# A change to a kernel

A Trainium2 kernel in raw Bass. Each change is traced through the code before it is run; then its result is given, and at the end why.

## The inputs

From the reference program:

~~~python
kernel_name = 'mk_seq_postln_d2_jaxref_r8_23d393'
~~~

The reference program's inputs, by name, type and shape:

~~~text
L0_attn_x: float32 [8, 512, 128]
L0_attn_Wqkv: float32 [128, 384]
L0_attn_Wproj: float32 [128, 128]
L0_ffn_ln_g: float32 [128]
L0_ffn_ln_b: float32 [128]
L0_ffn_Wr: float32 [128, 7]
L0_ffn_W1: float32 [7, 128, 512]
L0_ffn_W3: float32 [7, 128, 512]
L0_ffn_W2: float32 [7, 512, 128]
L0_ffn_W1s: float32 [128, 512]
L0_ffn_W3s: float32 [128, 512]
L0_ffn_W2s: float32 [512, 128]
L1_attn_Wq: float32 [128, 128]
L1_attn_Wk: float32 [128, 128]
L1_attn_Wv: float32 [128, 128]
L1_ffn_w1_w: float32 [512, 128]
L1_ffn_w1_s: float32 [512]
L1_ffn_w2_w: float32 [512, 128]
L1_ffn_w2_s: float32 [512]
L1_ffn_h1_w: float32 [512, 512]
L1_ffn_h1_s: float32 [512]
L1_ffn_h2_w: float32 [512, 512]
L1_ffn_h2_s: float32 [512]
L1_ffn_w3_w: float32 [128, 512]
L1_ffn_w3_s: float32 [128]
~~~

## The kernel

This version passes the check below. Parts that the changes do not touch are left out, as marked.

~~~python
import concourse.bass as bass
from concourse import mybir
from collections import namedtuple
from contextlib import ExitStack
F32 = mybir.dt.float32
BF16 = mybir.dt.bfloat16
F32R = mybir.dt.float32r
ALU = mybir.AluOpType
ACT = mybir.ActivationFunctionType
AX = mybir.AxisListType
P = 128
C = 128
B, T = 8, 512
QT = T // P
NT = B * QT
H, D = 16, 8
HG = 4
NG = H // HG
# ... lines 19 to 22 left out
def by_itself(eng, sem):
    eng.sem_inc(sem, 1)
def layernorm_phase(dve, out, src, stats, mv, rs, tmp, sem, n, past, phase, steps=None):
    var, y, half, t = (tmp[:, i, :] for i in range(4))
# ... lines 27 to 45 left out
    elif phase < 5 + 3 * NEWTON:
        k, part = divmod(phase - 5, 3)
        if part == 0:
            dve.tensor_tensor(t, y, y, ALU.mult).then_inc(sem, 1)
        elif part == 1:
# ... lines 51 to 66 left out
    var, y, half, t = (tmp[:, i, :] for i in range(4))
# ... lines 68 to 96 left out
def schedule(causal, wproj):
    PH = 3 if causal else QT
    LOOK = PH + 3
# ... lines 100 to 107 left out
    return PH, LOOK, chunks, seen, halves
RING = 4
LAG = 2
SB, MB = 2, 3
SLOT_ROWS = 8
KEYS = 3 * SLOT_ROWS
SHIFTED = KEYS + 2
PAIRS = ((0, 1), (2, 3))
MAX_ORDER = (2, 3, 0, 1)
def attention(nc, x, x_dram, ident, identb, mask, weights, wproj, tables, select, unit, causal, tag, first=None, ahead=None):
    PH, LOOK, chunks, seen, halves = schedule(causal, wproj)
    G = B * NG
    PHASES = G * PH
# ... lines 121 to 141 stand in the diff
    def turned_maxima(p):
        n, now = divmod(p + 3, PH)
        return n if now == 0 and 0 < n < G else None
# ... lines 145 to 153 stand in the diff
        S_AT[key] = len(S_AT)
    def m_slot(*key):
        M_AT[key] = len(M_AT)
# ... lines 157 to 168 stand in the diff
            m_slot("max", m, k)
    for p in range(LAST):
        for u in range(2):
            if p < PHASES:
                s_slot("exp", p, u)
# ... lines 174 to 182 stand in the diff
            s_slot("mT", turned_maxima(p))
        for k in range(HG):
            if p + LOOK < PHASES:
                m_slot("max", p + LOOK, k)
        for name, k in (("norm", pair_at(p, NORM_AT)),
                        ("proj", batch_at(p, F_PROJ, -1) if wproj is not None else None)):
            if k is not None:
                m_slot(name, k)
    with ExitStack() as ctx:
        def psum(name, shape, dt=F32):
            return ctx.enter_context(nc.psum_tensor(tag + name, shape, dt))
        def sbuf(name, shape, dt=F32):
            return ctx.enter_context(nc.sbuf_tensor(tag + name, shape, dt))
        def sem(name):
            return ctx.enter_context(nc.semaphore(tag + name))
        qst = [sbuf(f"qst{i}", [P, NG, T], F32R) for i in range(2)]
        kst = [sbuf(f"kst{i}", [P, NG, T], F32R) for i in range(2)]
        vst = [sbuf(f"vst{i}", [P, QT, H, VW]) for i in range(2)]
        prob = [sbuf(f"prob{i}", [P, HG, T]) for i in range(RING)]
        xT = sbuf("xT", [C, T])
        raw, rope = sbuf("raw", [C, 2, 2, T]), sbuf("rope", [C, 2, T])
        hi, lo = sbuf("hi", [C, 2, T], F32R), sbuf("lo", [C, 2, T], F32R)
# ... lines 205 to 218 left out
        ps_s = [psum(f"ps_s{i}", [P, 2, T]) for i in range(SB)]
        ps_o = psum("ps_o", [P, T])
        s_filled = sem("filled")
        s_taken = sem("taken")
# ... lines 223 to 234 left out
        s_rsqrt = sem("rsqrt")
# ... lines 236 to 244 left out
        def score_done(p):
            return S_AT["exp", p, 1] + 1
        with nc.Block() as block:
            @block.sync
            def _(sp):
                def max_rows(n):
                    sp.wait_ge(s_taken, S_AT["mT", n] + 1)
                    by_itself(sp, s_passed)
                    r, g = (n // NG) % 2, n % NG
                    for hh in range(HG):
                        row = VW * hh + KEYS
                        sp.dma_start(qst[r][row:row + 2, g, :].bitcast(F32), mrow[n % 2][2 * QT * hh:2 * QT * (hh + 1), :])\
                            .then_inc(s_mst[n % 2], 16)
                if x_dram is not None:
                    for b in range(2, B):
                        sp.dma_start(xb(b), x_dram[b]).then_inc(s_x[b], 16)
                    sp.dma_start(wproj[:, :], first.wproj_dram).then_inc(s_wproj, 16)
                max_rows(0)
                if ahead is not None:
                    ahead(sp)
                for p in range(PHASES):
                    if turned_maxima(p) is not None:
                        max_rows(turned_maxima(p))
# ... lines 268 to 274 stand in the diff
                    return
                eng.wait_ge(s_rope[i], done + step)
                if step == 1:
# ... lines 278 to 284 stand in the diff
                    ins = eng.tensor_tensor(lo[:, i, :], rope[:, i, :], hi[:, i, :].bitcast(F32), ALU.subtract)
                ins.then_inc(s_rope[i], 1)
            @block.gpsimd
            def _(pool):
                def split_max(n):
                    pool.wait_ge(s_mtaken, M_AT["max", n * PH + PH - 1, HG - 1] + 1)
                    if n >= 1:
                        pool.wait_ge(s_filled, S_AT["mT", n - 1] + 1)
# ... lines 293 to 295 left out
                def hide(p):
                    pool.wait_ge(s_taken, score_done(p))
                    by_itself(pool, s_passed)
                    full = prob[p % RING]
                    for j, q0, w, c0 in chunks[p % PH]:
# ... lines 301 to 304 left out
                def residual(b):
                    pool.wait_ge(s_mtaken, M_AT["norm", (b + 1) * NG // 2 - 1] + 1)
                    pool.tensor_tensor(xb(b), xb(b), y[:, :, :], ALU.add).then_inc(s_res, 1)
                def rsqrt(b):
                    pool.wait_ge(s_ln, (b + 1) * (2 * QT))
                    done = 6 * b
                    pool.tensor_scalar(var[:, :], mv[:, :, 1], EPS, None, ALU.add).then_inc(s_rsqrt, 1)
                    pool.wait_ge(s_rsqrt, done + 1)
                    pool.tensor_tensor(guess[:, :], var[:, :], power[:, :], ALU.pow).then_inc(s_rsqrt, 1)
                    pool.wait_ge(s_rsqrt, done + 2)
                    pool.tensor_tensor(work[:, :], guess[:, :], guess[:, :], ALU.mult).then_inc(s_rsqrt, 1)
                    pool.wait_ge(s_rsqrt, done + 3)
                    pool.tensor_tensor(work[:, :], work[:, :], var[:, :], ALU.mult).then_inc(s_rsqrt, 1)
                    pool.wait_ge(s_rsqrt, done + 4)
                    pool.tensor_scalar(work[:, :], work[:, :], -0.5, 1.5, ALU.mult, ALU.add).then_inc(s_rsqrt, 1)
                    pool.wait_ge(s_rsqrt, done + 5)
                    pool.tensor_tensor(rs[:, :], work[:, :], guess[:, :], ALU.mult).then_inc(s_rsqrt, 1)
                def normalise(b, part):
                    pool.wait_ge(s_rsqrt, 6 * (b + 1))
                    for i in range(2 * part, 2 * part + 2):
                        ins = pool.tensor_scalar(xb(b)[:, i, :], xb(b)[:, i, :], mv[:, i, 0:1], rs[:, i:i + 1],
                                                 ALU.subtract, ALU.mult)
                    ins.then_inc(s_scaled, 1)
# ... lines 328 to 340 left out
                for p in range(LAST + 2 * PH):
                    if turned_maxima(p) is not None:
                        split_max(turned_maxima(p))
                    if causal and p < PHASES:
                        hide(p)
                    for step in range(ROPE_STEPS):
                        for i in range(2):
                            b = batch_at(p, F_ROPE[i][step], 2)
                            if b is not None:
# ... lines 350 to 360 stand in the diff
                    return ps_s[S_AT[key] % SB][:, 0, :]
                def filled(*key):
                    act.wait_ge(s_filled, S_AT[key] + 1)
# ... lines 364 to 374 stand in the diff
                    else:
                        act.wait_ge(s_pv, (b - 1) * BATCH)
                    filled("v", b)
                    src = slot("v", b).rearrange("p (t h d) -> p t h d", t=QT, h=H)
                    for r in range(2):
# ... lines 380 to 393 stand in the diff
                        act.wait_ge(s_mst[n % 2], n // 2 * (HG * 16))
                    filled("mT", n)
                    act.activation(mrow[n % 2][:, :], slot("mT", n)[0:2 * HG * QT, 0:P // 2].bitcast(BF16), ACT.Copy)\
                        .then_inc(s_taken, 1)
                def turn_y(b):
                    filled("yT", b)
                    act.activation(yT[:, :], slot("yT", b), ACT.Copy).then_inc(s_taken, 1)
                def exp(p, u):
                    if u == 0 and p >= RING:
                        act.wait_ge(s_pv, p - RING + 1)
                    filled("exp", p, u)
                    w = sum(c[2] for c in chunks[p % PH])
                    h = PAIRS[u][0]
                    act.activation(prob[p % RING][:, h:h + 2, 0:w], ps_s[S_AT["exp", p, u] % SB][:, :, 0:w], ACT.Exp,
                                   scale=float(D) ** -0.5).then_inc(s_taken, 1)
                def evacuate(n):
                    act.wait_ge(s_pv, 2 * (n + 1) * PH)
                    if n >= 1:
                        act.wait_ge(s_mfilled, M_AT["norm", n - 1] + 1)
# ... lines 413 to 426 stand in the diff
                        if p < PHASES:
                            exp(p, u)
                        if job_at(p, u, AT_YT, -1) is not None:
                            turn_y(job_at(p, u, AT_YT, -1))
                        if job_at(p, u, AT_V, 1) is not None:
# ... lines 432 to 440 stand in the diff
                        turn_maxima(turned_maxima(p))
                    if pair_at(p, NORM_AT - 1) is not None:
                        evacuate(pair_at(p, NORM_AT - 1))
            @block.tensor
            def _(pe):
                def slot(*key):
                    n = S_AT[key]
                    if n >= SB:
                        pe.wait_ge(s_taken, n - SB + 1)
                    return ps_s[n % SB]
                def m_tile(*key):
                    n = M_AT[key]
                    if n >= MB:
                        pe.wait_ge(s_mtaken, n - MB + 1)
                    return ps_m[n % MB]
                def turn_x(b):
                    bank = slot("xT", b)
                    if x_dram is not None:
                        pe.wait_ge(s_x[b], 16)
# ... lines 460 to 472 stand in the diff
                    for i in range(QT):
# ... lines 474 to 488 stand in the diff
                    pe.transpose(bank[0:2 * HG * QT, 0, 0:P // 2].bitcast(BF16),
                                 mpart[:, :, :, :].rearrange("p h a i -> p (h a i)"), identb[:, :]).then_inc(s_filled, 1)
                def turn_o(n):
                    tile = m_tile("norm", n)
                    pe.wait_ge(s_oT, n + 1)
                    for i in range(QT):
                        last = pe.transpose(tile[:, P * i:P * i + P], oT[:, P * i:P * i + P], ident[:, :])
                    last.then_inc(s_mfilled, 1)
                def turn_y(b):
                    bank = slot("yT", b)
                    pe.wait_ge(s_mtaken, M_AT["norm", (b + 1) * NG // 2 - 1] + 1)
                    for i in range(QT):
                        last = pe.transpose(bank[:, 0, P * i:P * i + P], y[:, i, :], ident[:, :])
                    last.then_inc(s_filled, 1)
                def out_project(b):
                    tile = m_tile("proj", b)
                    pe.wait_ge(s_taken, S_AT["yT", b] + 1)
                    if b == 0:
                        pe.wait_ge(s_wproj, 16)
                    for i in range(QT):
                        last = pe.matmul(tile[:, P * i:P * i + P], yT[:, P * i:P * i + P], wproj[:, :],
                                         start=True, stop=True)
                    last.then_inc(s_mfilled, 1)
                def maxima(m, k):
                    n, ph = divmod(m, PH)
# ... lines 514 to 521 stand in the diff
                                         kst[r][rows(hh, KEYS), g, 0:w], start=True, stop=True)
                    last.then_inc(s_mfilled, 1)
                def scores(p, u):
                    n, ph = divmod(p, PH)
                    b, g = divmod(n, NG)
                    r = b % 2
                    tile = slot("exp", p, u)
                    if ph == 0 and u == 0:
                        pe.wait_ge(s_mst[n % 2], (n // 2 + 1) * (HG * 16))
                    for v, hh in enumerate(PAIRS[u]):
                        for j, q0, w, c0 in chunks[ph]:
                            last = pe.matmul(tile[:, v, c0:c0 + w], kst[r][rows(hh, SHIFTED), g, P * j:P * j + P],
                                             qst[r][rows(hh, SHIFTED), g, q0:q0 + w], start=True, stop=True)
                    last.then_inc(s_filled, 1)
                def weigh(p, half):
                    n, ph = divmod(p, PH)
                    b, g = divmod(n, NG)
                    if half == 0:
                        if causal:
                            pe.wait_ge(s_masked, p + 1)
                        else:
                            pe.wait_ge(s_taken, score_done(p))
                        if ph == 0 and n % 2 == 0 and n >= 1:
                            pe.wait_ge(s_oT, n // 2)
                    parts = halves[ph][half]
                    for j, q0, w, c0 in parts:
                        for hh in range(HG):
                            last = pe.matmul(ps_o[VW * hh:VW * hh + VW, q0:q0 + w], vst[b % 2][:, j, H // 2 * (g % 2) + HG * (g // 2) + hh, :],
                                             prob[p % RING][:, hh, c0:c0 + w], start=(n % 2 == 0 and ph == 0 and half == 0),
                                             stop=(n % 2 == 1 and ph == PH - 1), skip_group_check=True)
# ... lines 552 to 572 stand in the diff
                    old = p - LAG if 0 <= p - LAG < PHASES else None
                    ahead_max = p + LOOK < PHASES
                    for half in range(2):
                        if live:
                            scores(p, half)
                        if ahead_max:
                            maxima(p + LOOK, 2 * half)
                            maxima(p + LOOK, 2 * half + 1)
                        if old is not None:
                            weigh(old, half)
                        if job_at(p, half, AT_YT, -1) is not None:
                            turn_y(job_at(p, half, AT_YT, -1))
                        if job_at(p, half, AT_V, 1) is not None:
# ... lines 586 to 594 stand in the diff
                        turn_maxima(turned_maxima(p))
                    if pair_at(p, NORM_AT) is not None:
                        turn_o(pair_at(p, NORM_AT))
                    if wproj is not None and batch_at(p, F_PROJ, -1) is not None:
                        out_project(batch_at(p, F_PROJ, -1))
            @block.vector
            def _(dve):
                def m_filled(*key):
                    dve.wait_ge(s_mfilled, M_AT[key] + 1)
                    return ps_m[M_AT[key] % MB]
                def reduce_head(m, k):
                    n, ph = divmod(m, PH)
                    tile = m_filled("max", m, k)
                    if ph == 0 and k == 0 and n >= 2:
                        dve.wait_ge(s_mp, 2 * (n - 1))
                    h = MAX_ORDER[k]
                    for i, w, c0 in seen[ph]:
# ... lines 612 to 618 left out
                def norm(n):
                    b, g = divmod(n, NG // 2)
                    tile = m_filled("norm", n)
                    heads = tile[:, :].rearrange("p (i h r v) -> p i h r v", i=QT, h=HG, r=2)
                    if g == 0 and b >= 1:
                        dve.wait_ge(*((s_filled, S_AT["yT", b - 1] + 1) if wproj is not None else (s_res, b)))
                        by_itself(dve, s_passed)
                    dve.reciprocal(rden[n % 2][:, :, :, :], heads[:, :, :, :, D]).then_inc(s_norm, 1)
                    dve.wait_ge(s_norm, n + 1)
                    for r in range(2):
                        ins = dve.tensor_tensor(y[:, :, (2 * g + r) * HG * D:(2 * g + r + 1) * HG * D]
                                                .rearrange("p i (h d) -> p i h d", h=HG), heads[:, :, :, r, 0:D],
# ... lines 631 to 655 left out
                for p in range(LAST + 2):
                    for half in range(2):
# ... lines 658 to 660 left out
                        if batch_at(p, F_LN, -1) is not None:
                            moments(batch_at(p, F_LN, -1), half)
                    if pair_at(p, NORM_AT) is not None:
                        norm(pair_at(p, NORM_AT))
                    if wproj is not None and batch_at(p, F_PROJ, -1) is not None:
                        residual(batch_at(p, F_PROJ, -1))
# ... lines 667 to 676 left out
ST = E * ET
# ... lines 678 to 681 left out
PAY = 3 + PARTS
# ... lines 683 to 685 left out
def moe_ffn(nc, x, ident, identb, dram, tag="f0"):
    with ExitStack() as ctx:
        def psum(name, shape, dt=F32):
            return ctx.enter_context(nc.psum_tensor(tag + name, shape, dt))
        def sbuf(name, shape, dt=F32):
            return ctx.enter_context(nc.sbuf_tensor(tag + name, shape, dt))
        def sem(name):
            return ctx.enter_context(nc.semaphore(tag + name))
# ... lines 694 to 740 left out
        slot = sbuf("slot", [P, PAY, ST])
# ... lines 742 to 802 left out
        with nc.Block() as block:
            @block.sync
            def _(sp):
                for dst, src in ((ln_g[:, :], dram["ln_g"].rearrange("(c a) -> c a", a=1)),
# ... lines 807 to 809 left out
                    sp.dma_start(dst, src).then_inc(s_w, 16)
# ... lines 811 to 849 left out
            def _(pool):
# ... lines 851 to 860 left out
                for dst, n in ((iota_e, E), (iota_lo, P), (iota_hi, ST), (iota_t, NT)):
                    const(pool.iota(dst[:, :], pattern=[[1, n]], base=0, channel_multiplier=0,
# ... lines 863 to 880 left out
                def weights_low(n, raw, hi, lo):
                    pool.wait_ge(s_whi, n)
                    for i in range(2):
                        ins = pool.tensor_tensor(lo[i][:, :], raw[i][:, :], hi[i][:, :].bitcast(F32), ALU.subtract)
# ... lines 885 to 932 left out
            def _(act):
                act.wait_ge(s_w, 6 * 16)
                def norm(c):
# ... lines 936 to 940 left out
                    for i in range(QT):
                        k = c * QT + i
                        last = act.activation(nrm[r][:, i, :], x[:, k, :], ACT.Identity, scale=rs[:, k:k + 1],
                                              bias=shift[:, k:k + 1])
                    last.then_inc(s_nrm, 1)
                def turned(c):
# ... lines 947 to 950 left out
                    act.activation(stage[c % 2][:, :], ps_t[:, :], ACT.Identity, scale=ln_g[:, 0:1], bias=ln_b[:, 0:1])\
                        .then_inc(s_passed, 1)
                    act.activation(hT_hi[:, c * T:(c + 1) * T], ps_t[:, :], ACT.Identity, scale=ln_g[:, 0:1],
                                   bias=ln_b[:, 0:1]).then_inc(s_hT, 1)
                def logits(c):
                    act.wait_ge(s_lg, c + 1)
                    act.activation(logit[:, c * QT:(c + 1) * QT, :],
                                   (ps_r, ps_r2)[c % 2][:, 0:QT * E].rearrange("p (i e) -> p i e", i=QT), ACT.Copy)\
                        .then_inc(s_lge, 1)
                def unit(u, f, w, both):
# ... lines 961 to 963 left out
                    if both:
                        act.activation(copyb[f % 2][:, 0:w], ps_b[f % 2][:, 0:w], ACT.Copy).then_inc(s_passed, 1)
                    act.activation(gatea[f % 2][:, 0:w], ps_a[f % 2][:, 0:w], ACT.Silu).then_inc(s_gate, 1)
                def shared_out(c, n):
                    act.wait_ge(s_down, n)
                    act.activation(sharedT[:, bass.ds(c * T, T)], ps_y[:, :], ACT.Copy).then_inc(s_y, 1)
                def weights_high(raw, hi):
                    for i in range(2):
                        ins = act.activation(hi[i][:, :], raw[i][:, :], ACT.Copy)
# ... lines 973 to 976 left out
                turned(0)
                turned(1)
# ... lines 979 to 984 left out
                for c in range(2):
                    for f in range(FB):
                        unit(c * FB + f, f, T, True)
                        k = c * FB + f + 2
                        if k < B:
                            turned(k)
# ... lines 991 to 996 left out
                for f in range(FB):
                    unit(2 * FB + f, f, T, True)
# ... lines 999 to 1002 left out
                with act.Fori(3, BEFORE) as c:
                    for f in range(FB):
                        unit(c * FB + f, f, T, True)
# ... lines 1006 to 1008 left out
                for c in range(BEFORE):
                    act.wait_ge(s_sT, c + 1)
                    act.activation(sharedT[:, c * T:(c + 1) * T], (ps_a + ps_b)[c % 4][:, :], ACT.Copy).then_inc(s_row, 1)
                def rows(e, r):
# ... lines 1013 to 1015 left out
                    act.activation(xeT[r][:, :], ps_t[:, 0:SLOTS], ACT.Identity, scale=ln_g[:, 0:1],
                                   bias=ln_b[:, 0:1]).then_inc(s_passed, 1)
                    act.activation(xe_hi[r][:, :], ps_t[:, 0:SLOTS], ACT.Identity, scale=ln_g[:, 0:1],
                                   bias=ln_b[:, 0:1]).then_inc(s_xe, 1)
                def expert_out(e):
# ... lines 1021 to 1023 left out
                    act.activation(yeT[:, :], ps_y[:, 0:SLOTS], ACT.Copy).then_inc(s_y, 1)
                def expert(e, r, n, first=False, last=False):
                    loads = n + (1 if r else 0)
                    for f in range(FB):
                        unit(U_EXP + e * FB + f, f, SLOTS, False)
# ... lines 1029 to 1043 left out
                for c in range(BEFORE, B):
                    for f in range(FB):
                        unit(E * FB + c * FB + f, f, T, False)
# ... lines 1047 to 1052 left out
                for half in range(2):
                    act.wait_ge(s_ln2, (half + 1) * scale_steps(NT // 2))
                    for k in range(half * NT // 2, NT // 2 if half == 0 else NT - PAIR):
                        act.activation(x[:, k, :], x[:, k, :], ACT.Identity, scale=rs2[:, k:k + 1],
                                       bias=shift2[:, k:k + 1]).then_inc(s_passed, 1)
            @block.tensor
            def _(pe):
# ... lines 1060 to 1075 left out
                def up(u, f, w_hi, w_lo, hi, lo, w):
                    if not (isinstance(u, int) and u < 2):
                        pe.wait_ge(s_hid, u - 1)
                    for i, bank in enumerate((ps_a[f % 2], ps_b[f % 2])):
                        wh, wl = (part[i][:, P * f:P * f + P] for part in (w_hi, w_lo))
                        pe.matmul(bank[:, 0:w], wh, hi, start=True, stop=False)
                        pe.matmul(bank[:, 0:w], wl, hi, start=False, stop=False)
                        last = pe.matmul(bank[:, 0:w], wh, lo, start=False, stop=True)
# ... lines 1084 to 1104 left out
                def turn(c, bank):
                    for i in range(QT):
                        last = pe.transpose(bank[:, P * i:P * i + P], sharedT[:, c * T + P * i:c * T + P * i + P],
# ... lines 1108 to 1188 left out
                def behind(f):
# ... lines 1190 to 1196 left out
                shared(BEFORE, U_END, BEFORE + E, (w2[0], SLOTS), behind)
# ... lines 1198 to 1202 left out
            def route(dve):
                steps = [0]
                def step(ins, at=None):
# ... lines 1206 to 1208 left out
                    assert at is None or at == steps[0], (at, steps[0])
# ... lines 1210 to 1242 left out
                pos, lo, hi = smalli
                step(dve.tensor_scalar(pos[:, :], rank[:, :], -1.0, None, ALU.add))
                step(dve.tensor_scalar(lo[:, :], pos[:, :], P - 1, None, ALU.bitwise_and))
                step(dve.tensor_scalar(hi[:, :], pos[:, :], P.bit_length() - 1, None, ALU.arith_shift_right))
                lof, hif = small[2], small[3]
                step(dve.tensor_copy(lof[:, :], lo[:, :]))
                step(dve.tensor_copy(hif[:, :], hi[:, :]))
# ... lines 1250 to 1264 left out
                filled = pay[:, :, 0, :]
                step(dve.tensor_tensor(filled, iota_hi[:, :].unsqueeze(1).to_broadcast([P, TC, ST]),
# ... lines 1267 to 1270 left out
                step(dve.tensor_scalar(pay[:, :, 2, :], filled, iota_p[:, 0:1], None, ALU.mult))
                for i in range(PARTS):
                    step(dve.tensor_tensor(pay[:, :, 3 + i, :], filled,
# ... lines 1274 to 1276 left out
                step(dve.tensor_copy(slot[:, :, :], ps_t[:, 0:PAY * ST].rearrange("p (a h) -> p a h", a=PAY)), RT_SLOT)
                step(dve.scalar_tensor_tensor(stmp[0][:, :], slot[:, 1, :], float(P), slot[:, 2, :], ALU.mult, ALU.add))
                step(dve.tensor_scalar(stmp[2][:, :], slot[:, 0, :], -1.0, 1.0, ALU.mult, ALU.add))
                step(dve.tensor_tensor(stmp[1][:, :], stmp[2][:, :], spare[:, :], ALU.mult))
                step(dve.tensor_tensor(token[:, :], stmp[1][:, :], stmp[0][:, :], ALU.add))
                step(dve.tensor_tensor(sgate[:, :], slot[:, 3 + PARTS - 1, :], slot[:, 3 + PARTS - 2, :], ALU.add))
                step(dve.tensor_tensor(sgate[:, :], sgate[:, :], slot[:, 3, :], ALU.add), RT_STEPS)
            @block.vector
            def _(dve):
# ... lines 1286 to 1299 left out
                def gated(e):
                    dve.wait_ge(s_yeT, e + 1)
                    by_itself(dve, s_passed)
                    for i in range(ET):
                        ins = dve.tensor_tensor(ye[:, bass.ds((e * ET + i) * C, C)],
# ... lines 1305 to 1317 left out
                def expert(e, r, first=False, last=False):
                    for f in range(FB):
                        product(U_EXP + e * FB + f, f, SLOTS)
                        if f == 0 and not last:
                            dve.wait_ge(s_whi, e + 3)
                            by_itself(dve, s_passed)
                            for i, raw in enumerate((w1[1 - r], w3[1 - r])):
                                ins = dve.tensor_tensor(we_lo[1 - r][i][:, :], raw[:, :], we_hi[1 - r][i][:, :].bitcast(F32),
# ... lines 1326 to 1367 left out
class DenseWeights:
    SHAPES = {"w1": [P, FB, C], "w2": [P, FB, C], "h1": [P, FB, FF], "h2": [P, FB, FF], "w3": [P, 1, FF]}
    def __init__(self, nc, ctx, dram, tag="f1w_"):
        self.nc, self.dram = nc, dram
        self.raw = {w: ctx.enter_context(nc.sbuf_tensor(tag + w, shape, F32)) for w, shape in self.SHAPES.items()}
        self.scale = {w: ctx.enter_context(nc.sbuf_tensor(tag + w + "s", shape[:2], F32))
                      for w, shape in self.SHAPES.items()}
        self.sem = ctx.enter_context(nc.semaphore(tag + "loaded"))
        self.loads = 2 * len(self.SHAPES)
    def load(self, sp):
        for w in self.SHAPES:
            sp.dma_start(self.raw[w][:, :, :], self.dram[w + "_w"].rearrange("(o p) i -> p o i", p=P)).then_inc(self.sem, 16)
            with self.nc.allow_non_contiguous_dma(reason="a few hundred scales"):
                sp.dma_start(self.scale[w][:, :], self.dram[w + "_s"].rearrange("(o p) -> p o", p=P)).then_inc(self.sem, 16)
def dense_ffn(nc, x, ident, weights, out_rows, tag="f1"):
    with ExitStack() as ctx:
        def psum(name, shape, dt=F32):
            return ctx.enter_context(nc.psum_tensor(tag + name, shape, dt))
        def sbuf(name, shape, dt=F32):
            return ctx.enter_context(nc.sbuf_tensor(tag + name, shape, dt))
        def sem(name):
            return ctx.enter_context(nc.semaphore(tag + name))
        raw, sc, s_w = weights.raw, weights.scale, weights.sem
        shapes = {"w1": [P, 1, FF], "w2": [P, 1, FF], "h1": [P, FB, FF], "h2": [P, FB, FF], "w3": [P, FB, C]}
        w_hi = {w: sbuf(w + "_hi", shape, F32R) for w, shape in shapes.items()}
        w_lo = {w: sbuf(w + "_lo", shape, F32R) for w, shape in shapes.items()}
        half = sbuf("half", [P, FB])
# ... lines 1395 to 1417 left out
        s_hi = sem("hi")
        s_lo = sem("lo")
# ... lines 1420 to 1437 left out
        def layer_no(c, n, f, last=False):
# ... lines 1439 to 1442 left out
        with nc.Block() as block:
# ... lines 1444 to 1466 left out
            def _(act):
                for n, (w, blocks) in enumerate(TURNS):
                    act.wait_ge(s_wt, n + 1)
                    src = (ps_a + ps_b)[n % 4]
                    if w == "w3":
                        dst = w_hi[w][:, :, :].rearrange("p k c -> p (k c)")
                    else:
                        dst = w_hi[w][:, blocks[0][0], :]
                    act.activation(dst, src[:, :], ACT.Copy).then_inc(s_wc, 1)
                act.wait_ge(s_sc, 2)
                def turned(c):
                    act.wait_ge(s_xt, c + 1)
                    act.activation(x_hi[:, :], ps_t[:, :], ACT.Copy).then_inc(s_xc, 1)
# ... lines 1480 to 1486 left out
                def gate_hi(c, f):
                    act.wait_ge(s_g, 2 * (c * FB + f + 1))
                    act.activation(hid_hi[0][:, f, :], gated_h[f % 2][:, :], ACT.Copy).then_inc(s_hi, 1)
                def layer(c, n, last):
                    w = ("h1", "h2")[n]
                    for f in range(FB):
# ... lines 1493 to 1498 left out
                        act.activation(hid_hi[n + 1][:, f, :], gelu_h[f % 2][:, :], ACT.Copy).then_inc(s_hi, 1)
                        if n == 0 and f == 2 and not last:
                            turned(c + 1)
                def out(c):
                    act.wait_ge(s_y, c + 1)
                    act.activation(yT[:, :], ps_y[:, :], ACT.Copy, scale=sc["w3"][:, 0:1]).then_inc(s_yc, 1)
# ... lines 1505 to 1518 left out
                turned(0)
# ... lines 1520 to 1526 left out
            def _(pool):
                def low(no, dst, src, hi):
                    pool.wait_ge(s_hi, no + 1)
                    by_itself(pool, s_passed)
                    pool.tensor_tensor(dst, src[:, :], hi.bitcast(F32), ALU.subtract).then_inc(s_lo, 1)
# ... lines 1532 to 1546 left out
            def _(pe):
                for n, (w, blocks) in enumerate(TURNS):
                    if n == 0:
                        pe.wait_ge(s_w, weights.loads * 16)
# ... lines 1551 to 1553 left out
                    for i, (k, o) in enumerate(blocks):
                        last = pe.transpose((ps_a + ps_b)[n % 4][:, P * i:P * i + P], raw[w][:, o, P * k:P * k + P],
# ... lines 1556 to 1559 left out
                def products(out, w, k, f, hi, lo, start, stop):
                    cols = slice(P * f, P * f + P)
                    pe.matmul(out, w_hi[w][:, k, cols], hi, start=start, stop=False)
                    pe.matmul(out, w_lo[w][:, k, cols], hi, start=False, stop=False)
                    return pe.matmul(out, w_hi[w][:, k, cols], lo, start=False, stop=stop)
# ... lines 1565 to 1628 left out
            def _(dve):
                dve.wait_ge(s_w, weights.loads * 16)
# ... lines 1631 to 1634 left out
                for n, (w, blocks) in enumerate(TURNS):
                    dve.wait_ge(s_wc, n + 1)
                    if w == "w3":
                        hi, lo = (part[w][:, :, :].rearrange("p k c -> p (k c)") for part in (w_hi, w_lo))
                    else:
                        hi, lo = (part[w][:, blocks[0][0], :] for part in (w_hi, w_lo))
                    dve.tensor_tensor(lo, (ps_a + ps_b)[n % 4][:, :], hi.bitcast(F32), ALU.subtract).then_inc(s_wl, 1)
# ... lines 1642 to 1690 left out
def prologue(nc, x, x_in, ident, identb, mask, wqkv, heads0, wq1, heads1, tables, angles, select, unit, first):
    with ExitStack() as ctx:
        def sbuf(name, shape, dt=F32):
            return ctx.enter_context(nc.sbuf_tensor("pre_" + name, shape, dt))
        def sem(name):
            return ctx.enter_context(nc.semaphore("pre_" + name))
# ... lines 1697 to 1701 left out
        s_select = sem("select")
        s_turn = sem("turn")
        s_done = sem("done")
        with nc.Block() as block:
            @block.sync
            def _(sp):
                sp.dma_start(w0[:, :], wqkv).then_inc(s_w0, 16)
                sp.dma_start(x[:, 0:QT, :], x_in[0]).then_inc(first.x[0], 16)
                for dst, src in zip(w1, wq1):
                    sp.dma_start(dst[:, :], src).then_inc(s_w1, 16)
                sp.dma_start(x[:, QT:2 * QT, :], x_in[1]).then_inc(first.x[1], 16)
            @block.scalar
            def _(act):
                for i in range(2):
                    for hh in range(HG):
                        act.dma_start(tables[VW * hh:VW * hh + VW, i, :],
                                      angles[i].unsqueeze(1).to_broadcast([D, NG, T])).then_inc(first.tables, 16)
# ... lines 1719 to 1736 left out
            def _(dve):
                def columns(out, name, src):
                    heads = src.rearrange("c (g h e t) -> c g h e t", g=NG, h=HG, t=2)
                    dst = out[name][:, :].rearrange("c (h e t g) -> c g h e t", h=HG, t=2, g=NG)
                    other = out[name + "t"][:, :].rearrange("c (h e t g) -> c g h e t", h=HG, t=2, g=NG)
                    for t in range(2):
                        dve.tensor_copy(dst[:, :, :, :, t], heads[:, :, :, :, t])
                        ins = dve.tensor_copy(other[:, :, :, :, t], heads[:, :, :, :, 1 - t])
                    ins.then_inc(s_done, 1)
                def values(out, src):
                    dve.tensor_copy(out[:, :].rearrange("c (r g e) -> c r g e", r=2, g=NG // 2),
                                    src.rearrange("c (g r e) -> c r g e", r=2, g=NG // 2)).then_inc(s_done, 1)
                pieces = ident[:, :].rearrange("p (h d g) -> p g h d", h=HG, d=D)
                spread = select[:, :, :, :, :].rearrange("p i a g (h s d) -> p i a s g h d", h=HG, d=D)
                lanes = ident[:, :].rearrange("p (h r) -> p r h", h=HG)
                dve.memset(select[:, :, :, :, :].bitcast(F32), 0.0).then_inc(s_select, 1)
                dve.wait_ge(s_const, 6)
                for k in range(2):
                    dve.reduce_sum(unit[:, 1 + k:2 + k], lanes[:, KEYS + k, :], AX.X).then_inc(s_select, 1)
                dve.wait_ge(s_select, 3)
                dve.tensor_tensor(unit[:, 0:1], unit[:, 1:2], unit[:, 2:3], ALU.subtract).then_inc(s_select, 1)
                for i, parts in enumerate(((0, 0, 1), (0, 1, 0))):
                    for slot, part in enumerate(parts):
                        dve.tensor_copy(spread[:, i, part, slot, :, :, :], pieces[:, :, :, :]).then_inc(s_select, 1)
# ... lines 1761 to 1778 left out
def transformer(nc, ins, angles, normed, acc, out):
    with ExitStack() as ctx:
        def sbuf(name, shape, dt=F32):
            return ctx.enter_context(nc.sbuf_tensor(name, shape, dt))
# ... lines 1783 to 1785 left out
        select, unit = sbuf("select", [P, 2, 2, NG, P], F32R), sbuf("unit", [P, 3])
# ... lines 1787 to 1789 left out
        with ExitStack() as early:
            def early_sbuf(name, shape, dt=F32):
                return early.enter_context(nc.sbuf_tensor(name, shape, dt))
# ... lines 1793 to 1798 left out
            prologue(nc, x, x_in, ident, identb, mask, ins["L0_attn_Wqkv"], heads0,
                     [ins["L1_attn_W" + n] for n in "qkv"], heads1, tables, angles, select, unit, first)
            attention(nc, x, x_in, ident, identb, mask, heads0, wproj, tables, select, unit, True, "a0_", first=first)
# ... lines 1802 to 1804 left out
        weights = DenseWeights(nc, ctx, {n + s: ins["L1_ffn_" + n + s] for n in DenseWeights.SHAPES for s in ("_w", "_s")})
        attention(nc, x, None, ident, identb, None, heads1, None, tables, select, unit, False, "a1_", ahead=weights.load)
        dense_ffn(nc, x, ident, weights,
# ... lines 1808 to 1812 left out
def kernel(**inputs):
# ... lines 1814 to 1818 left out
    arrays, ins = {}, {}
# ... lines 1820 to 1823 left out
        ins[name] = put(name, _np.ascontiguousarray(inputs[name]))
    inv = (1.0 / 10000.0 ** (_np.arange(0, D, 2, dtype=_np.float32) / D)).astype(_np.float32)
    angle = (_np.arange(T, dtype=_np.float32)[:, None] * inv[None, :]).astype(_np.float32)
    angles = [put(name, _np.ascontiguousarray(_np.stack(pair, axis=-1).reshape(T, D).T.astype(_np.float32)))
# ... lines 1828 to 1834 left out
~~~

## The check

Each version is built for the chip and then run in the instruction-level simulator with its race detector on. The run must end, and the outputs must be finite and agree with the reference within bounds. A version can fail by a data race, a semaphore race, a deadlock, NaN or inf, wrong values, a read of memory that it has not written, or a refusal by the build. The simulator fills memory that was never written with NaN and refuses most reads of bytes that still belong to an earlier tile. The race detector takes semaphore waits and drains, with what follows from them, as order. Queue order serves between TensorE's matmuls and transposes, except in the row-tile case below; on another engine it does not order a compute instruction's write after an earlier compute instruction's read, whatever the distance. It also counts as data races, when nothing orders them, two engines on one PSUM bank and 32-partition quadrant, reads included; two matmuls from different row tiles of one tiling mode into one bank and quadrant; and two Pool instructions in which different Q7 cores both read or both write the same 16 partitions, the cores being counted from each operand's start partition. A wait on an engine's compute instruction covers its earlier compute instructions. Most reads of SBUF or PSUM bytes last written under another tensor's name are refused, padding included.

## Change 1, to the kernel above

~~~diff
--- before.py
+++ after.py
@@ -121,21 +121,23 @@
     BATCH = NG * PH
     LAST = PHASES + BATCH
     if causal:
-        AT_STACK = {(0, 0): (0, 0), (1, 0): (1, 0), (0, 1): (6, 0), (1, 1): (10, 0)}
-        AT_V, AT_XT, AT_HEADS, AT_YT = (2, 0), (3, 0), ((4, 0), (7, 0)), (5, 0)
-        F_ROPE = ((5, 6, 7, 9), (8, 10, 11, 11))
+        AT_STACK = (((0, 0), (2, 0), (7, 0), (7, 1)), ((4, 0), (6, 0), (8, 0), (9, 0)))
+        AT_HEADS = (((4, 1), (5, 0)), ((10, 1), (11, 0)))
+        AT_V, AT_XT, AT_YT = (1, 1), (3, 0), (5, 1)
+        F_ROPE = ((5, 6, 8, 8), (11, 12, 13, 14))
         F_PROJ, F_LN = 6, 7
-        F_RSQRT, F_NORMAL, LATE = 2, (3, 4), -2
+        F_RSQRT, F_NORMAL = 9, (15, 16)
     else:
-        AT_STACK = {(0, 0): (0, 0), (1, 0): (1, 0), (0, 1): (7, 0), (1, 1): (12, 0)}
-        AT_V, AT_XT, AT_HEADS, AT_YT = (2, 0), (3, 0), ((4, 0), (6, 0)), None
-        F_ROPE = ((5, 6, 8, 9), (7, 8, 13, 14))
+        AT_STACK = (((0, 0), (7, 0), (10, 0), (12, 0)), ((1, 0), (8, 0), (11, 0), (14, 0)))
+        AT_HEADS = (((4, 0), (4, 1)), ((6, 0), (6, 1)))
+        AT_V, AT_XT, AT_YT = (2, 0), (3, 0), None
+        F_ROPE = ((5, 6, 13, 14), (7, 8, 15, 15))
         F_RES, F_LN = 3, 4
-        F_RSQRT, F_NORMAL, LATE = 10, (11, 12), -1
+        F_RSQRT, F_NORMAL = 10, (11, 12)
     NORM_AT = 2
     def batch_at(p, f, behind=0):
-        b, now = divmod(p, BATCH)
-        return b + behind if now == f and 0 <= b + behind < B else None
+        b, now = divmod(p - f, BATCH)
+        return b + behind if p >= f and now == 0 and 0 <= b + behind < B else None
     def pair_at(p, ph):
         n, now = divmod(p, PH)
         return n // 2 - 1 if now == ph and n % 2 == 0 and 0 < n <= G else None
@@ -145,9 +147,16 @@
     def job_at(p, half, at, behind):
         return batch_at(p, at[0], behind) if at is not None and half == at[1] else None
     def stacked(p, u):
-        for (i, part), at in AT_STACK.items():
-            if job_at(p, u, at, 1) is not None:
-                return job_at(p, u, at, 1), i, part
+        for i in range(2):
+            for g in range(NG):
+                if job_at(p, u, AT_STACK[i][g], 1) is not None:
+                    return job_at(p, u, AT_STACK[i][g], 1), i, g
+        return None
+    def projected(p, u):
+        for i in range(2):
+            for turned in range(2):
+                if job_at(p, u, AT_HEADS[i][turned], 2) is not None:
+                    return job_at(p, u, AT_HEADS[i][turned], 2), i, turned
         return None
     S_AT, M_AT = {}, {}
     def s_slot(*key):
@@ -157,12 +166,13 @@
     for b in range(2):
         s_slot("xT", b)
         for i in range(2):
-            s_slot("heads", b, i)
+            for turned in range(2):
+                s_slot("heads", b, i, turned)
         if b == 0:
             s_slot("v", 0)
-            for half in range(2):
+            for g in range(NG):
                 for i in range(2):
-                    s_slot("stack", 0, i, half)
+                    s_slot("stack", 0, i, g)
     s_slot("mT", 0)
     for m in range(LOOK):
         for k in range(HG):
@@ -174,9 +184,8 @@
             for name, at, behind in (("yT", AT_YT, -1), ("v", AT_V, 1), ("xT", AT_XT, 2)):
                 if job_at(p, u, at, behind) is not None:
                     s_slot(name, job_at(p, u, at, behind))
-            for i in range(2):
-                if job_at(p, u, AT_HEADS[i], 2) is not None:
-                    s_slot("heads", job_at(p, u, AT_HEADS[i], 2), i)
+            if projected(p, u) is not None:
+                s_slot("heads", *projected(p, u))
             if stacked(p, u) is not None:
                 s_slot("stack", *stacked(p, u))
         if turned_maxima(p) is not None:
@@ -268,7 +277,7 @@
             def rope_step(eng, b, i, step):
                 done = ROPE_STEPS * b
                 if step == 0:
-                    eng.wait_ge(s_taken, S_AT["heads", b, i] + 1)
+                    eng.wait_ge(s_taken, S_AT["heads", b, i, 1] + 1)
                     if first is not None and b < 2 and i == 0:
                         eng.wait_ge(first.tables, 2 * HG * 16)
                     eng.tensor_tensor(raw[:, i, :, :], raw[:, i, :, :], tables[:, :, :], ALU.mult).then_inc(s_rope[i], 1)
@@ -278,7 +287,7 @@
                     ins = eng.tensor_tensor(rope[:, i, :], raw[:, i, 0, :], raw[:, i, 1, :], ALU.add)
                 elif step == 2:
                     if b >= 1:
-                        eng.wait_ge(s_filled, S_AT["stack", b - 1, i, 1] + 1)
+                        eng.wait_ge(s_filled, S_AT["stack", b - 1, i, NG - 1] + 1)
                         by_itself(eng, s_passed)
                     ins = eng.tensor_copy(hi[:, i, :], rope[:, i, :])
                 else:
@@ -350,11 +359,11 @@
                                 rope_step(pool, b, i, step)
                     if wproj is None and batch_at(p, F_RES, -1) is not None:
                         residual(batch_at(p, F_RES, -1))
-                    if batch_at(p, F_RSQRT, LATE) is not None:
-                        rsqrt(batch_at(p, F_RSQRT, LATE))
+                    if batch_at(p, F_RSQRT, -1) is not None:
+                        rsqrt(batch_at(p, F_RSQRT, -1))
                     for part in range(2):
-                        if batch_at(p, F_NORMAL[part], LATE) is not None:
-                            normalise(batch_at(p, F_NORMAL[part], LATE), part)
+                        if batch_at(p, F_NORMAL[part], -1) is not None:
+                            normalise(batch_at(p, F_NORMAL[part], -1), part)
             @block.scalar
             def _(act):
                 def slot(*key):
@@ -364,11 +373,11 @@
                 def turn_x(b):
                     filled("xT", b)
                     act.activation(xT[:, :], slot("xT", b), ACT.Copy).then_inc(s_taken, 1)
-                def heads(b, i):
-                    if b >= 1:
+                def heads(b, i, turned):
+                    if b >= 1 and turned == 0:
                         act.wait_ge(s_rope[i], ROPE_STEPS * (b - 1) + 2)
-                    filled("heads", b, i)
-                    act.activation(raw[:, i, :, :], ps_s[S_AT["heads", b, i] % SB][:, :, :], ACT.Copy).then_inc(s_taken, 1)
+                    filled("heads", b, i, turned)
+                    act.activation(raw[:, i, turned, :], slot("heads", b, i, turned), ACT.Copy).then_inc(s_taken, 1)
                 def values(b):
                     if b < 2:
                         act.wait_ge(s_vinit, VINIT)
@@ -380,14 +389,13 @@
                         half = slice(H // 2 * r, H // 2 * (r + 1))
                         ins = act.activation(vst[b % 2][:, :, half, HALF * r:HALF * r + D], src[:, :, half, :], ACT.Copy)
                     ins.then_inc(s_taken, 1)
-                def stack(b, i, half):
-                    filled("stack", b, i, half)
-                    dst = (kst, qst)[i][b % 2][:, 2 * half:2 * half + 2, :]
-                    tile = ps_s[S_AT["stack", b, i, half] % SB]
+                def stack(b, i, g):
+                    filled("stack", b, i, g)
+                    dst = (kst, qst)[i][b % 2][:, g, :]
                     if i == 0:
-                        ins = act.activation(dst, tile[:, :, :], ACT.Identity, bias=unit[:, 0:1])
+                        ins = act.activation(dst, slot("stack", b, i, g), ACT.Identity, bias=unit[:, 0:1])
                     else:
-                        ins = act.activation(dst, tile[:, :, :], ACT.Copy)
+                        ins = act.activation(dst, slot("stack", b, i, g), ACT.Copy)
                     ins.then_inc(s_taken, 1)
                 def turn_maxima(n):
                     if n >= 2:
@@ -413,14 +421,16 @@
                     act.activation(oT[:, :], ps_o[:, :], ACT.Copy).then_inc(s_oT, 1)
                 turn_x(0)
                 for i in range(2):
-                    heads(0, i)
+                    for turned in range(2):
+                        heads(0, i, turned)
                 values(0)
-                for half in range(2):
+                for g in range(NG):
                     for i in range(2):
-                        stack(0, i, half)
+                        stack(0, i, g)
                 turn_x(1)
                 for i in range(2):
-                    heads(1, i)
+                    for turned in range(2):
+                        heads(1, i, turned)
                 turn_maxima(0)
                 for p in range(LAST):
                     for u in range(2):
@@ -432,9 +442,8 @@
                             values(job_at(p, u, AT_V, 1))
                         if job_at(p, u, AT_XT, 2) is not None:
                             turn_x(job_at(p, u, AT_XT, 2))
-                        for i in range(2):
-                            if job_at(p, u, AT_HEADS[i], 2) is not None:
-                                heads(job_at(p, u, AT_HEADS[i], 2), i)
+                        if projected(p, u) is not None:
+                            heads(*projected(p, u))
                         if stacked(p, u) is not None:
                             stack(*stacked(p, u))
                     if turned_maxima(p) is not None:
@@ -460,13 +469,11 @@
                     for i in range(QT):
                         last = pe.transpose(bank[:, 0, P * i:P * i + P], xb(b)[:, i, :], ident[:, :])
                     last.then_inc(s_filled, 1)
-                def heads(b, i):
-                    tile = slot("heads", b, i)
+                def heads(b, i, turned):
+                    bank = slot("heads", b, i, turned)
                     pe.wait_ge(s_taken, S_AT["xT", b] + 1)
-                    for turned in range(2):
-                        ins = pe.matmul(tile[:, turned, :], weights["kq"[i] + ("", "t")[turned]][:, :], xT[:, :],
-                                        start=True, stop=True)
-                    ins.then_inc(s_filled, 1)
+                    pe.matmul(bank[:, 0, :], weights["kq"[i] + ("", "t")[turned]][:, :], xT[:, :],
+                              start=True, stop=True).then_inc(s_filled, 1)
                 def values(b):
                     bank = slot("v", b)
                     pe.wait_ge(s_taken, S_AT["xT", b] + 1)
@@ -474,15 +481,12 @@
                         last = pe.matmul(bank[:, 0, P * i:P * i + P], xT[:, P * i:P * i + P], weights["v"][:, :],
                                          start=True, stop=True)
                     last.then_inc(s_filled, 1)
-                def stack(b, i, half):
-                    tile = slot("stack", b, i, half)
-                    if half == 0:
+                def stack(b, i, g):
+                    bank = slot("stack", b, i, g)
+                    if g == 0:
                         pe.wait_ge(s_rope[i], ROPE_STEPS * (b + 1))
-                    for v in range(2):
-                        g = 2 * half + v
-                        pe.matmul(tile[:, v, :], select[:, i, 0, g, :], hi[:, i, :], start=True, stop=False)
-                        last = pe.matmul(tile[:, v, :], select[:, i, 1, g, :], lo[:, i, :], start=False, stop=True)
-                    last.then_inc(s_filled, 1)
+                    pe.matmul(bank[:, 0, :], select[:, i, 0, g, :], hi[:, i, :], start=True, stop=False)
+                    pe.matmul(bank[:, 0, :], select[:, i, 1, g, :], lo[:, i, :], start=False, stop=True).then_inc(s_filled, 1)
                 def turn_maxima(n):
                     bank = slot("mT", n)
                     pe.wait_ge(s_mp, 2 * (n + 1))
@@ -514,8 +518,8 @@
                     b, g = divmod(n, NG)
                     r = b % 2
                     tile = m_tile("max", m, k)
-                    if g % 2 == 0 and ph == 0 and k == 0:
-                        pe.wait_ge(s_taken, S_AT["stack", b, 1, g // 2] + 1)
+                    if ph == 0 and k == 0:
+                        pe.wait_ge(s_taken, S_AT["stack", b, 1, g] + 1)
                     hh = MAX_ORDER[k]
                     for i, w, c0 in seen[ph]:
                         last = pe.matmul(tile[:, c0:c0 + w], qst[r][rows(hh, KEYS), g, P * i:P * i + P],
@@ -552,21 +556,24 @@
                     if parts and (half == 1 or not halves[ph][1]):
                         last.then_inc(s_pv, 1)
                 turn_x(0)
-                heads(0, 0)
-                heads(0, 1)
+                for i in range(2):
+                    for turned in range(2):
+                        heads(0, i, turned)
                 values(0)
-                stack(0, 0, 0)
-                stack(0, 1, 0)
+                for i in range(2):
+                    stack(0, i, 0)
                 for m in range(LOOK):
                     for k in range(HG):
                         maxima(m, k)
-                    if m < 2:
-                        stack(0, m, 1)
-                    if m == 2:
-                        turn_x(1)
-                    if m in (2, 3):
-                        heads(1, m - 2)
-                    if m == PH:
+                        if m < 2 and k % 2 == 1:
+                            stack(0, k // 2, m + 1)
+                        if m == 2 and k % 2 == 1:
+                            stack(0, k // 2, 3)
+                        if m == 2 and k == 3:
+                            turn_x(1)
+                        if m in (3, 4) and k % 2 == 1:
+                            heads(1, m - 3, k // 2)
+                    if m == max(PH, 4):
                         turn_maxima(0)
                 for p in range(LAST):
                     live = p < PHASES
@@ -586,9 +593,8 @@
                             values(job_at(p, half, AT_V, 1))
                         if job_at(p, half, AT_XT, 2) is not None:
                             turn_x(job_at(p, half, AT_XT, 2))
-                        for i in range(2):
-                            if job_at(p, half, AT_HEADS[i], 2) is not None:
-                                heads(job_at(p, half, AT_HEADS[i], 2), i)
+                        if projected(p, half) is not None:
+                            heads(*projected(p, half))
                         if stacked(p, half) is not None:
                             stack(*stacked(p, half))
                     if turned_maxima(p) is not None:
~~~

### Trace

1. The hunks in order.
 - Schedule tables: `AT_STACK`, `AT_HEADS` now hold one entry per bank of work; `F_ROPE`, `F_RSQRT`, `F_NORMAL` move; `LATE` goes; `batch_at` accepts f beyond BATCH.
 - `stacked` and `projected` return one job per (p, u).
 - `S_AT` keys: heads (b, i, turned), stack (b, i, g).
 - `rope_step` waits on `heads b,i,1` and `stack b-1,i,NG-1`.
 - Pool: rsqrt and normalise with -1.
 - ACT: heads and stack evacuate one 512-column bank into `raw[:, i, turned, :]` and `kst`/`qst[b%2][:, g, :]`.
 - PE: heads and stack write `bank[:, 0, :]`; maxima waits for every g; the prologue order is respread.

2. Tables. NG = 4. Causal: PH 3, LOOK 6, BATCH 12, PHASES 96, LAST 108. Full: PH 4, LOOK 7, BATCH 16, PHASES 128, LAST 144. Could `projected` or `stacked` drop a job because two share a (p, u)? Causal stacks sit at 0.0, 2.0, 7.0, 7.1 and 4.0, 6.0, 8.0, 9.0; heads at 4.1, 5.0, 10.1, 11.0. Full stacks sit at 0, 7, 10, 12 and 1, 8, 11, 14; heads at 4.0, 4.1, 6.0, 6.1. Each list is free of duplicates, so nothing is dropped.

3. `batch_at`: for f < BATCH, `p - f` divisible by BATCH with `p >= f` gives the old quotient. For f = 15, causal, p = 15 gives b = 0, then -1, hence None; p = 27 gives 0. The last job, batch 7, needs quotient 8: p = 111, and 112 for f = 16. Pool's loop is `range(LAST + 2 * PH)` = 114, so both run. The old (3, 4) with -2 landed on the same p values.

4. Slot order in the prologue. `S_AT`: xT0, heads 0 (00, 01, 10, 11), v0, stacks g0i0, g0i1, g1i0 ... g3i1, xT1, heads 1, mT0. PE: stacks g0 first; m=0 k=1, 3 give g1; m=1 gives g2; m=2 gives g3, then `turn_x(1)` at k=3; m=3 gives heads(1,0,0), (1,0,1); m=4 gives (1,1,0), (1,1,1); then `m == max(PH, 4)` turns the maxima. LOOK is 6 or 7, so m=4 exists. ACT lists the same order. All three agree.

5. Slot order in the main loop: exp, yT, v, xT, heads, stack, and mT after both halves, on all three. `slot` on PE waits for taken n - 1, so two buffers alternate correctly.

6. Do maxima meet their stack in time, or does PE wait for work that it issues later? Causal: group g of batch b+1 starts at local p = 6 + 3g: 6, 9, 12, 15; the q stacks sit at 4, 6, 8, 9. Full: 9, 13, 17, 21 against 1, 8, 11, 14. Prologue: maxima(3, 0), causal, needs stack(0,1,1), issued at m=0; the full one at m=4 likewise; g=2 comes in the main loop. The wait names only i = 1, so the k stack must be evacuated first: 0<4, 2<6, 7.0<8, 7.1<9 and 0<1, 7<8, 10<11, 12<14. ACT's increment on the later q copy covers the k copy.

7. Overwriting `kst`/`qst[(b+1)%2]`, last read by batch b-1. The earliest stack is at p = 12b, after scores(12b-1) on PE. ACT's `filled("stack", ...)` waits for a later PE instruction, covering those reads. The DMA into the `KEYS` rows was awaited by PE through `s_mst` before scores, so the rewrite follows it; the next DMA waits `S_AT["mT", n] + 1`, behind the stack.

8. `hi`/`lo` reuse. Step 2 of rope b+2 waits for `S_AT["stack", b + 1, i, 3] + 1`. Causal: stack at 12b+7 (u=1), step at 12b+8; i=1 at 12b+9 and 12b+13. Full: 12 and 13, 14 and 15. Pool never waits on something issued behind its own hide: `hide(p)` comes before the rope at each p. `lo`, in step 3, follows the step 2 wait. Next use: stack(b+2,1,0) at 12b+16, with step 3 at 12b+14; full i=0 at 16 with step 3 at 14. PE's `s_rope[i]` wait at g == 0 covers all four groups.

9. `raw`. The ACT wait is now only at `turned == 0`: `ROPE_STEPS * (b - 1) + 2`, i.e. step 1 of the previous batch has read both halves, and the turned=1 copy follows it on the same queue. That step for i=1 runs at p = 12b, the heads at 12b+10. Step 0 waits for `heads b,i,1`, later on ACT than turned=0. Heads i=0 end at (5,0), rope at 5; i=1 end at (11,0), rope at 11. Complete data each time.

10. `values` moved to (1,1) causal. xT of batch b+1 is replaced at (3,0), so it is still the right one. ACT waits `s_pv >= 12b`; weigh(12b-1) is issued at PE step 12b+1, before `values` in that step. The count is reachable with nothing behind it needed. Then `evacuate` at the end of 12b+1 frees `ps_o` before weigh(12b). No cycle here.

11. yT at (5,1): norm 2b-1 at 12b+2 precedes it, proj at 6 follows, and DVE's norm(2b) at 12b+8 waits for it. Orderly.

12. rsqrt at 12b+9 waits `s_ln`; moments sit at 12b+7 on DVE, whose own need for `s_mp` reaches Pool work about three phases back, and PE's need for `s_masked` two back. Pool standing at 9 does not starve them. Overwriting `rs`, `var`: normalise(b-1) at 12b+16 is issued before rsqrt(b) at 12b+21. Pool queue order is no proof, but `rs` is written after `wait_ge(s_rsqrt, done + 5)`, increments of Pool instructions behind normalise, so those reads are covered. `mv` is rewritten at 12b+19; normalise(b-1) ends at 12b+16, as before, and DVE's wait is in left-out lines that the diff does not alter.

13. Prologue rope for batch 1: the caller is left out. If DVE ran it between maxima, the later heads(1) at m=4 could block PE. The `b < 2 and i == 0` table wait would be redundant for b=1 on the engine that did b=0, which suggests another engine; that is not proof. On Pool nothing before `turn_maxima(0)` in PE's order needs it, so heads(1,1,1) is reached.

14. Legality: the matmuls write 512 fp32 columns, one bank, `start=True` then `stop=True` in one group. By the Trainium skill's PSUM page one output fits one bank and the first matmul clears that bank's bits; the other bank of the tile holds no open group. ACT writes F32R as before, shapes [128, 512] on both sides. SBUF does not grow.

15. Weighing: slot order, deadlines and reuse all close. The riskiest new access is ACT's `vst` write at (1,1), closed by `act.wait_ge(s_pv, (b - 1) * BATCH)` with weigh issued ahead of it. Residual doubt is the unseen prologue of DVE and Pool. The forecast is that it passes.

Verdict before the run: it passes the check (chance of passing: 85 in 100).

### Result

The version passed the check. It also gave the right result on a Trainium2 chip.

## Why change 1 passed

A near version failed with a data race:

~~~text
RaceCondition: Single-core race (core 0)
READ(a0_rope) without proper synchronization with prior op WRITE(a0_rope) which is Pool instruction #33, but this READ is only synchronized with Pool instructions through #31.
Prior Instruction I-390 :  PL TensorTensor wait:S[a0_rope1]>=5 out=[dt.float32@a0_rope_set+512:[[1024, 128], [1, 512]]] in=[dt.float32@a0_raw_set+1024:[[2048, 128], [1, 512]], dt.float32@a0_raw_set+1536:[[2048, 128], [1, 512]]] op=AluOpType.add  update:S[a0_rope1]++1
Current Instruction I-398 :  PL TensorCopy out=[dt.float32r@a0_hi_set+512:[[1024, 128], [1, 512]]] in=[dt.float32@a0_rope_set+512:[[1024, 128], [1, 512]]]  update:S[a0_rope1]++1
~~~

From that version to this one:

~~~diff
--- before.py
+++ after.py
@@ -138,5 +138,5 @@
     def batch_at(p, f, behind=0):
         b, now = divmod(p - f, BATCH)
-        return b + behind if now == 0 and 0 <= b + behind < B else None
+        return b + behind if p >= f and now == 0 and 0 <= b + behind < B else None
     def pair_at(p, ph):
         n, now = divmod(p, PH)
~~~

The easiest place to break is `batch_at`, now that causal `F_ROPE` reaches 12, 13 and 14 with `BATCH` = 12 and `behind` = 2. Without `p >= f`, p = 0, 1, 2 give a quotient of -1, and -1 + 2 = 1. Pool would then issue steps 1, 2 and 3 of rope for batch 1, i = 1, at p = 0, 1, 2. The first intended main-loop job there is batch 2, at p = 12, 13, 14.

The message fits. I-390 is the add of step 1, `S[a0_rope1]>=5`, which is `done + step` = 4 + 1, and I-398 is the `tensor_copy` of step 2, on the same columns. Step 2 waits for 6. Likely the prologue's batch 1 rope, in left-out lines, had already counted that far, so the wait was met before the extra add and ordered nothing behind it. The message confirms only Pool instructions through #31 as ordered, and the add is #33.

The deciding rule comes from the message and the check: a read on Pool needs a wait or an explicit drain that covers Pool's earlier write, and Pool queue order does not supply one. With `p >= f` each step runs once per batch, so `eng.wait_ge(s_rope[i], done + step)` again names its own producer. The full schedule has no f of 16 or more with `behind` 2.

The trace in hindsight. The forecast was right. Steps 4 to 10 carry it: slot order, stack deadlines, and reuse of `kst`/`qst`, `hi`/`lo`, `raw` and `xT` recount correctly. Step 3 is incomplete: it tests f = 15 and 16 with behind -1, where the result is None even without the guard, and does not test `F_ROPE`'s 12, 13, 14 with behind 2, the case the guard exists for. Step 13 rested on left-out prologue lines and a guess from the table wait; step 12 left `mv` partly to unseen lines. The pass settles both for the simulator, and the correct result was also seen on the chip.

To carry over. When a schedule offset may reach or exceed the period, evaluate the quotient at the first trips for every offset together with its `behind`; a negative quotient plus a positive `behind` can name a real batch and repeat a job whose semaphore counts are already met.
